# A change to a kernel

A Trainium2 kernel in raw Bass for eight cores. Each change is traced through the code before it is run; then its result is given, and at the end why.

## The inputs

From the reference program:

~~~python
kernel_name = 'mk_prb_d1_jaxref_2048_7d9f79'
def setup_inputs(seed: int = 0):
    np.random.seed(seed)
    _w = jnp.asarray
    def _L0_attn_setup():
        import jax, jax.numpy as jnp
        import numpy as np
        C = 8.0
        B, S, D = (4, 4096, 2048)
        key = jax.random.key(seed)
        k1, k2, k3, k4 = jax.random.split(key, 4)
        x = jax.random.normal(k1, (B, S, D), dtype=jnp.float32)
        std = 1.0 / np.sqrt(D)
        Wa = jax.random.normal(k2, (D, D), dtype=jnp.float32) * std
        Wx = jax.random.normal(k3, (D, D), dtype=jnp.float32) * std
        ba = jnp.zeros((D,), dtype=jnp.float32)
        bx = jnp.zeros((D,), dtype=jnp.float32)
        u = jax.random.uniform(k4, (D,), minval=0.9, maxval=0.999, dtype=jnp.float32)
        Lam = -jnp.log(u ** (-1.0 / C) - 1.0)
        return {'x': x, 'Wa': Wa, 'Wx': Wx, 'ba': ba, 'bx': bx, 'Lam': Lam}
    _L0_attn_in = _L0_attn_setup()
    def _L0_ffn_setup():
        import jax, jax.numpy as jnp
        import numpy as np
        RANK = 64
        SCALING = 1.0 / RANK
        TEMPERATURE = 1.0
        key = jax.random.key(seed)
        k_x, k_a, k_b, k_w = jax.random.split(key, 4)
        B_, S, D = (4, 2048, 2048)
        E, R, O = (8, RANK, 2048)
        x = jax.random.normal(k_x, (B_, S, D), dtype=jnp.float32)
        A = jax.random.normal(k_a, (E, R, D), dtype=jnp.float32) * (1.0 / np.sqrt(D))
        Bw = jax.random.normal(k_b, (E, O, R), dtype=jnp.float32) * 0.02
        Wr = jax.random.normal(k_w, (E, D), dtype=jnp.float32) * (1.0 / np.sqrt(D))
        br = jnp.zeros((E,), dtype=jnp.float32)
        return {'x': x, 'A': A, 'B': Bw, 'Wr': Wr, 'br': br}
    _L0_ffn_in = _L0_ffn_setup()
    _d = {
        "L0_attn_x": _L0_attn_in["x"],
        "L0_attn_Wa": _L0_attn_in["Wa"],
        "L0_attn_Wx": _L0_attn_in["Wx"],
        "L0_attn_ba": _L0_attn_in["ba"],
        "L0_attn_bx": _L0_attn_in["bx"],
        "L0_attn_Lam": _L0_attn_in["Lam"],
        "L0_ffn_A": _L0_ffn_in["A"],
        "L0_ffn_B": _L0_ffn_in["B"],
        "L0_ffn_Wr": _L0_ffn_in["Wr"],
        "L0_ffn_br": _L0_ffn_in["br"],
    }
    _x0 = _d["L0_attn_x"]
    _d["L0_attn_x"] = jax.random.normal(jax.random.fold_in(jax.random.key(seed), 1), (8, 2048, 2048), dtype=_x0.dtype)
    del _x0
    return _d
~~~

## The kernel

This version passes the check below. Parts that the changes do not touch are left out, as marked.

~~~python
import numpy as np
from contextlib import ExitStack
import concourse.bass as bass
import concourse.mybir as mybir
from concourse.bass_utils import run_bass_kernel_spmd
F32 = mybir.dt.float32
BF16 = mybir.dt.bfloat16
F16 = mybir.dt.float16
AF = mybir.ActivationFunctionType
ALU = mybir.AluOpType
AX = mybir.AxisListType.X
S = 2048
D = 2048
EPS = 1e-5
XS = 128.0
class Sem:
    def __init__(self, handle, name, marks, known):
        self.h = handle
        self.n = 0
        self.known = known
        self.at = marks.setdefault(name, {})
    def up(self, *key, by=1):
        self.n += by
        self.at[key] = self.n
        return self.h
    def __getitem__(self, key):
        key = key if isinstance(key, tuple) else (key,)
        return self, self.at[key] if self.known else self.at.get(key, 0)
class Eng:
    def __init__(self, e):
        self.e = e
        self.met = {}
    def wait_ge(self, *marks):
        for sem, v in marks:
            if self.met.get(id(sem), 0) < v:
                self.met[id(sem)] = v
                self.e.wait_ge(sem.h, v)
UNITS = 16
NR = 4
LA = 3
EU = (-2, -1)
XCOMBO = {"P1": 0, "P6": 1, "P7": 2, "P4": 3, "P2": 4, "P5": 5, "P3": 6}
SOURCE = {"P1": "A11", "P2": "A12", "P6": "S2", "P5": "S1", "P7": "S3",
          "P3": "S4", "P4": "A22"}
XD, WB, YB0 = 16, 6, 7
EORD = (("P5", "P6", "P7", "P3", "P4"), ("P6", "P5", "P7", "P3", "P4"))
MADE = {"T3": (2, 1, 0), "X3": (3, 4, 1)}
def items():
    out = [(0, u, n) for n in ("P1", "P2") for u in EU]
    for c in range(2):
        out += [(c, u, n) for n in EORD[c] for u in EU]
        out += [(c, 0, "P1"), (c, 0, "P2")]
        for u in range(UNITS):
            y, last = u % 2 == 1, u == UNITS - 1
            out.append((c, u, "P6"))
            out += [(c, u, "H0")] if y else []
            out.append((c, u, "P5"))
# ... lines 58 to 70 left out
ITEMS = items()
NP = len(ITEMS)
AT = {it: q for q, it in enumerate(ITEMS)}
# ... lines 74 to 82 left out
        r = {"A11": r["A11"], "A12": r["S2"], "A21": r["A22"], "A22": r["S1"],
             "S1": r["A21"], "S2": r["A12"]}
        for u in range(UNITS):
            out[c, u] = r
            if u < UNITS - 1:
                r = {"A11": r["S1"], "A12": r["A11"], "A21": r["A21"],
                     "A22": r["S2"], "S1": r["A12"], "S2": r["A22"]}
    for p in out.values():
        p["S3"], p["S4"] = p["A21"], p["A12"]
    return out
ROLE = roles()
GATED = [(0, 0), (0, 1), (1, 0), (1, 1), (0, 2), (0, 3), (1, 2), (1, 3)]
SPLITS = ((0, (0, 4)), (3, (6,)), (0, (5, 3)), (2, (2, 1)))
def extras():
    before, after = {}, {}
    def put(where, q, *step):
        where.setdefault(q, []).append(step)
    for c in range(2):
        put(before, AT[c, -1, "P7"], "router", c, 0)
        put(before, AT[c, -1, "P3"], "gates", c, 0)
        put(before, AT[c, -2, "P4"], "router", c, 1)
        q = AT[c, 0, "P1"]
        put(before, q, "gates", c, 1)
        for n in range(8):
            put(after, q + n - 1, "rows", c, n)
            put(before, q + n, "gated", c, n)
        for hp in range(8):
            put(after, AT[c, 2 * hp, "P2"], "bt load", c, hp)
    q = AT[0, 1, "P1"]
    for n in range(32):
        put(before, q + n * 6 // 7, "later load", n)
        put(after, q + n * 6 // 7 + 1, "later sum", n)
    put(after, q + 28, "roots")
    for hh, q in ((0, q + 29), (1, q + 79)):
        put(after, q, "diagonals", hh)
        put(before, q + 1, "spread", hh, 0)
        put(before, q + 2, "spread", hh, 1)
        put(before, q + 3, "land", 8 * hh)
        for kt in range(8):
            r, s = q + 5 + 6 * kt, 8 * hh + kt
            for k in range(4):
                put(after, r + k, "build", s, k)
            put(before, r + 2, "keep", s, 0)
            put(before, r + 2, "keep", s, 1)
            put(before, r + 4, "keep", s, 2)
            put(before, r + 4, "keep", s, 3)
            if kt < 7:
                put(before, r + 4, "land", s + 1)
    last = UNITS - 1
    for name, parts in (("P1", ((0, 0),)), ("P2", ((4, 0),)), ("P6", ((1, 0), (1, 1))),
                        ("P5", ((5, 0),)), ("H1", ((0, 1), (5, 1))), ("P7", ((2, 0), (2, 1))),
                        ("H2", ((4, 1),)), ("P3", ((6, 0), (6, 1))), ("P4", ((3, 0), (3, 1)))):
        for j, h in parts:
            put(after, AT[0, last, name] + 1, "reload", j, h)
    return before, after
def plan():
    steps = []
    add = steps.append
    before, after = extras()
    def item(q):
        add(("combine", q + LA + 1))
        steps.extend(before.get(q, ()))
        add(("product", q))
        add(("prep", q + LA))
        steps.extend(after.get(q, ()))
        add(("post", q))
    add(("constants",))
    for tb in range(2):
        for n in range(XD):
            add(("x load", tb, n))
    for name in ("A11", "A12"):
        for u in EU:
            add(("load", 0, u, name))
    for u in EU:
        for name in ("A21", "A22"):
            add(("load", 0, u, name))
    for n in range(XD):
        add(("mean", 0, n))
    add(("mean out", 0))
    for n in range(XD):
        add(("centre", 0, n))
    add(("scale", 0))
    for n in range(XD):
        add(("mean", 1, n))
    for kt in range(8):
        add(("norm", 0, kt))
        add(("split", 0, kt))
        if kt == 3:
            add(("mean out", 1))
    add(("prep", 0))
    for n in range(XD):
# ... lines 174 to 177 left out
    for kt in range(8):
# ... lines 179 to 185 left out
    for kt in range(8):
# ... lines 187 to 198 left out
    for kt in range(8):
# ... lines 200 to 211 left out
    for kt in range(8):
# ... lines 213 to 219 left out
    add(("post", 5))
    for q in range(6, NP):
        item(q)
    return steps
def program(marks, known):
    nc = bass.Bass("TRN2", target_bir_lowering=False)
    def din(name, shape, dt=F32):
        return nc.dram_tensor(name, shape, dt, kind="ExternalInput").ap()
    xin = din("x", [S, D])
    xT = din("xT", [D, S])
    wu = din("wu", [18, 4, 128, 1024])
    btu = din("btu", [16, 128, 512])
# ... lines 232 to 239 left out
    out = nc.dram_tensor("out", [D, S], F32, kind="ExternalOutput").ap()
    hgd = nc.dram_tensor("hgd", [2, 4, 128, 2048], BF16, kind="Internal").ap()
    xd = nc.dram_tensor("xd", [7, 128, 8, 2, 512], F16, kind="Internal").ap()
    top = ExitStack()
    def sem(name):
        return Sem(top.enter_context(nc.semaphore(name)), name, marks, known)
    def sb(name, shape, dt=F32):
        return top.enter_context(nc.sbuf_tensor(name, shape, dt))
# ... lines 248 to 275 left out
    ring = [sb(f"ring{j}", [128, 2048], BF16) for j in range(NR)]
# ... lines 277 to 281 left out
    bank = [top.enter_context(nc.psum_tensor(f"pb{j}", [128, 512], F32))
# ... lines 283 to 290 left out
    land_in = [sem(f"land_in{j}") for j in range(2)]
# ... lines 292 to 294 left out
    hg_in = [sem(f"hg_in{j}") for j in range(NR)]
    hg_out = [sem(f"hg_out{j}") for j in range(2)]
    y_out = [sem(f"y_out{j}") for j in range(4)]
    pe_stat, pe_made, pe_spread, pe_gate, pe_prod, pe_y = (
        sem(n) for n in ("pe_stat", "pe_made", "pe_spread", "pe_gate", "pe_prod", "pe_y"))
    act_x, act_g, act_w, act_r = (sem(n) for n in ("act_x", "act_g", "act_w", "act_r"))
    pool_x, pool_g, pool_w = (sem(n) for n in ("pool_x", "pool_g", "pool_w"))
# ... lines 302 to 304 left out
    def ks(kt):
        return slice(kt * 128, kt * 128 + 128)
    def tcols(c, tb):
        return slice(c * 1024 + tb * 512, c * 1024 + tb * 512 + 512)
    def half(t, j):
        return t[:, j * 512:j * 512 + 512]
    def xc(j, kt, lo=False):
        o = kt * 1024 + (512 if lo else 0)
        return xs[j][:, o:o + 512]
    def x32(j, kt):
        return xs[j][:, kt * 1024:kt * 1024 + 1024].bitcast(F32)
    def source(tb, n):
        return ch[n][:] if tb else x32(1 if n < 8 else 3, n % 8)
    wb = [w[:] for w in wf] + [aux[:], btb[:].bitcast(F32)]
    auxh = [half(aux, o) for o in range(2)]
    T = [half(pa, i) for i in range(5)]
    BMT = T[0]
    DIAG = [[pa[:, 512 + 512 * w + 128 * i:640 + 512 * w + 128 * i] for i in range(4)]
            for w in range(2)]
    LT = [pa[:, 512 + 256 * i:768 + 256 * i] for i in range(4)]
    PAIR = [pa[:, 1536 + 512 * i:2048 + 512 * i].bitcast(F16).rearrange(
        "p (s w n) -> p s w n", s=2, w=2) for i in range(2)]
    sign16 = T[4].bitcast(BF16)
    SIGN = {1: sign16[:, 256:384], -1: sign16[:, 384:512]}
    MB, VB, TMPB = (4, 6), (5, 7), (4, 6, 5)
    MEAN = [half(ring[3][:].bitcast(F32), tb) for tb in range(2)]
    RB, GB = (4, 5), (6, 7)
    C_, SCB, YB = 3, 2, (4, 5, 6, 7)
    S1B, S2B, XSB = ch[0], ch[1], ch[13]
    AB, IB, SB = [ch[j] for j in (2, 3, 4, 5)], [ch[j] for j in (6, 6, 7, 8)], ch[9:13]
    HT = {(0, 0): T[0], (1, 0): T[1], (0, 1): T[2], (1, 1): T[3], (2, 1): ch[6][:],
          (3, 1): ch[7][:], (2, 0): ch[8][:], (3, 0): ch[9][:]}
    LG, GX = (ch[10], ch[11]), (ch[12], ch[13])
    SG = [ch[14][:].bitcast(BF16), ch[15][:].bitcast(BF16)]
    def rt(c, hp, blk):
        j = blk if c or hp == 7 else blk % 2
        return (ch[14][:], ch[15][:], T[3], T[4])[j], rt_in[j]
    def rt_before(c, hp, blk):
        if hp == 0 and c == 0:
            return gating_done(0)
        if hp == 0:
            return gating_done(1)
        if c == 0 and hp == 7 and blk >= 2:
            return kept(15)
        return (dve_r["out", c, hp - 1, blk if c else 2 + blk % 2],)
    def wr_view(o):
        return bass.AP(wrhl, o, [[512, 128], [32, 16], [1, 8]])
    wr_src = bass.AP(pa, 4 * 512, [[2816, 128], [8, 16], [1, 8]])
    def tiles(first, step, n=2):
        return bass.AP(pa, 512 + 256 * first, [[2816, 128], [256 * step, n], [1, 256]])
    all_tiles = bass.AP(pa, 512, [[2816, 128], [512, 2], [256, 2], [1, 256]])
    all_means = bass.AP(pa, 0, [[2816, 128], [256, 2], [0, 2], [1, 256]])
    all_scales = bass.AP(bank[SCB], 0, [[512, 128], [256, 2], [0, 2], [1, 256]])
    def split_source(m):
        first, slots = SPLITS[m]
        return tiles(first, 1, len(slots))
    def split_into(m, w):
        return PAIR[m % 2][:, 0:len(SPLITS[m][1]), w, :]
    def kept(s):
        return [pair_out[m % 2][n][s, m] for m in (2, 3) for n in range(2)]
    def g4(t):
        return bass.AP(t, 0, [[32, 128], [8, 4], [1, 8]])
    def g4b(t):
        return bass.AP(t, 0, [[4, 128], [1, 4], [0, 8]])
    def g4s(t, o):
        return bass.AP(t, o, [[32, 128], [8, 4]])
    def hilo(q):
        r = ring[q % NR]
        return r[:, 0:1024], r[:, 1024:2048]
    def split_of(c, j, kt):
        if c:
            return (slot_in[j][kt // 4][j],)
        by_dve = j in (2, 3) or (j == 6 and kt % 2)
        return act_x["hi", j, kt], (dve_x if by_dve else pool_x)["lo", j, kt]
    def centred(tb, n):
        return (pool_x if n % 3 == 2 else dve_x)["centred", tb, n]
    def split_tile(j, kt):
        return {0: (source(0, kt), dve_x["norm", 0, kt]),
                4: (source(0, kt + 8), dve_x["norm", 0, kt + 8]),
                6: (source(1, kt + 8), dve_x["norm", 1, kt + 8]),
                5: (source(1, kt), dve_x["first T1", kt]), 1: (source(1, kt), dve_x["first T2", kt])}[j]
    def weight_of(q):
        return act_w["hi", q], pool_w["lo", q]
    def used(q):
        return (pe_y if ITEMS[q][2][0] == "H" else pe_prod)[q]
    def gating_done(c):
        return (act_g["hi", c, 7], pool_g["lo", c, 7], hg_out[0][c, 6], hg_out[1][c, 7],
                pe_gate["rows", c, 7], dve_g["gated", c, 7])
    def before(c, hp):
        return (c, hp - 1) if hp else (c - 1, 7)
    def weight_source(c, u, name):
        src = SOURCE[name]
        if src[0] == "A":
            again = u < 0 and src == "A22"
            return (wb_in[ROLE[c, u][src]]["again" if again else src, c, u],)
        return (dve_w[src, c, u],)
    NAME = {j: name for name, j in XCOMBO.items()}
    def sync_program(sync):
        q = Eng(sync)
        def load(c, u, name, key=None):
            r = ROLE[c, u][name]
            blk = ("A11", "A12", "A21", "A22").index(name)
            sync.dma_start(wb[r], wu[u + 2, blk]).then_inc(
                wb_in[r].up(key or name, c, u, by=16), 16)
        def residual(c, hp, blk):
            t, t_in = rt(c, hp, blk)
            sync.dma_start(t, xT[ks(hp + 8 * (blk // 2)), tcols(c, blk % 2)]).then_inc(
                t_in.up(c, hp, blk, by=16), 16)
        def store(c, hp, blk):
            q.wait_ge(dve_r["out", c, hp, blk])
            sync.dma_start(out[ks(hp + 8 * (blk // 2)), tcols(c, blk % 2)],
                           SB[blk][:]).then_inc(y_out[blk].up(c, hp, by=16), 16)
        def prep(i):
            if i >= NP:
                return
            c, u, name = ITEMS[i]
            n, last = u + 1, u == UNITS - 1
            if u < 0:
                if name == "P5":
                    q.wait_ge(*weight_of(i), dve_w["S2", c, u])
                    load(c, u, "A22", "again")
                elif name == "P7":
                    q.wait_ge(*weight_of(i))
                    load(c, 0, "A21" if n == 0 else "A12")
                elif name == "P3" and n < 0:
                    q.wait_ge(*weight_of(i))
                    load(c, 0, "A22")
                elif name == "P3":
                    q.wait_ge(*weight_of(AT[c, -1, "P6"]), dve_w["S4", c, -1])
                    load(c, 0, "A11")
            elif last and c == 1:
                return
            elif name == "P2" and last:
                q.wait_ge(act_w["bt", c, 7, 1], pool_w["bt", c, 7, 1])
                load(1, -2, "A11")
            elif name == "P5":
                q.wait_ge(*weight_of(i))
                load(1, -2, "A12") if last else load(c, n, "A11")
            elif name == "P7":
                q.wait_ge(dve_w["S3", c, u], dve_w["S2", c, u], *weight_of(AT[c, u, "P1"]))
                load(1, -1, "A11") if last else load(c, n, "A12")
                q.wait_ge(*weight_of(i))
                load(1, -1, "A12") if last else load(c, n, "A21")
            elif name == "P3":
                q.wait_ge(dve_w["S4", c, u], *weight_of(AT[c, u, "P6"]))
                load(1, -2, "A21") if last else load(c, n, "A22")
                if last:
                    q.wait_ge(*weight_of(i))
                    load(1, -2, "A22")
            elif name == "P4" and last:
                q.wait_ge(*weight_of(i))
                load(1, -1, "A21")
        def post(i):
            c, u, name = ITEMS[i]
            hp, last = u // 2, u == UNITS - 1
            if u < 0:
                return
            if u % 2 == 0 and hp > 0:
                if name == "P2" and c == 0:
                    for blk in (2, 3):
                        q.wait_ge(dve_r["out", c, hp - 1, blk - 2])
                        residual(c, hp - 1, blk)
                elif name == "P6":
                    store(c, hp - 1, 0)
                    store(c, hp - 1, 1)
                elif name == "P7":
                    store(c, hp - 1, 2)
                elif name == "P3":
                    store(c, hp - 1, 3)
            elif u % 2 == 1 and name == "P6":
                for blk in range(4 if c else 2):
                    q.wait_ge(*rt_before(c, hp, blk))
                    residual(c, hp, blk)
            elif u % 2 == 1 and name == "H3" and last and c == 0:
                q.wait_ge(used(i))
                load(1, -1, "A22")
                for blk in (2, 3):
                    q.wait_ge(*rt_before(c, hp, blk))
                    residual(c, hp, blk)
            elif name == "P4" and last:
                for blk in range(4):
                    store(c, hp, blk)
        for step in steps:
            k, a = step[0], step[1:]
            if k == "constants":
                sync.dma_start(ones[:], on_d).then_inc(cst_in.up("ones", by=16), 16)
            elif k == "x load":
                tb, n = a
                sync.dma_start(source(tb, n), xT[ks(n), tcols(0, tb)]).then_inc(
                    x_in[tb][n].up("x", by=16), 16)
            elif k == "load":
                load(*a)
            elif k == "keep":
                s, m = a
                hh, kt, slots = s // 8, s % 8, SPLITS[m][1]
                q.wait_ge(act_x["pair", s, m], pool_x["pair", s, m])
                for n, j in enumerate(slots):
                    sync.dma_start(xd[j, :, kt, :, hh * 256:hh * 256 + 256],
                                   PAIR[m % 2][:, n]).then_inc(
                        pair_out[m % 2][n].up(s, m, by=16), 16)
            elif k == "reload":
                j, h = a
# ... lines 507 to 510 left out
                sync.dma_start(xs[j][:, h * 4096:h * 4096 + 4096],
                               xd[j, :, h * 4:h * 4 + 4].rearrange("p k w n -> p (k w n)")
                               ).then_inc(slot_in[j][h].up(j, by=16), 16)
            elif k == "bt load":
                c, hp = a
                for o in range(2):
                    if hp == 0:
                        q.wait_ge(*weight_of(AT[c, -2, "P6"]), dve_w["S4", c, -2])
                    else:
                        q.wait_ge(act_w["bt", c, hp - 1, o], pool_w["bt", c, hp - 1, o])
                    sync.dma_start(auxh[o], btu[hp + 8 * o]).then_inc(
                        bt_in[o].up("bt", c, hp, by=16), 16)
            elif k == "prep":
                prep(*a)
            elif k == "post":
                post(*a)
        for blk in range(4):
            q.wait_ge(y_out[blk][1, 7])
        q.wait_ge(hg_out[0][1, 6], hg_out[1][1, 7])
    def tensor_program(tensor):
        q = Eng(tensor)
# ... lines 532 to 547 left out
        def y(i):
            c, u, name = ITEMS[i]
            hp, kb = u // 2, int(name[1])
            hi, lo = hilo(i)
            q.wait_ge(hg_in[i % NR][i])
            for o in range(2):
                bh = btb[:, o * 1024 + kb * 128:o * 1024 + kb * 128 + 128]
                bl = btb[:, o * 1024 + 512 + kb * 128:o * 1024 + 512 + kb * 128 + 128]
                q.wait_ge(act_w["bt", c, hp, o], pool_w["bt", c, hp, o])
                for tb in range(2):
                    blk = 2 * o + tb
                    if kb == 0 and hp > 0:
                        q.wait_ge(dve_r["y", c, hp - 1, blk])
                    elif kb == 0:
                        q.wait_ge((act_g["logits", c, 0], act_g["logits", c, 1],
                                   dve_g["gated", c, 6], dve_g["gated", c, 7])[blk])
                    mh, ml = half(hi, tb), half(lo, tb)
                    for n, (w, m) in enumerate(((bh, mh), (bh, ml), (bl, mh))):
                        mm = tensor.matmul(bank[YB[blk]][:], w, m,
                                           start=(kb == 0 and n == 0), stop=(kb == 3 and n == 2),
                                           skip_group_check=True)
                    if kb == 3:
                        mm.then_inc(pe_y.up("y", c, hp, blk), 1)
            if kb == 3:
                pe_y.at[i,] = pe_y.n
            else:
                mm.then_inc(pe_y.up(i), 1)
        def bank_before(c, u, name):
            if name == "P6":
                return act_r["copy", c, u, "P1"]
            if name == "P7":
                return act_r["copy", c, u, "P6"]
            if name == "P4":
                return act_r["copy", c, u, "P7"]
# ... lines 582 to 594 left out
        def product(i):
            c, u, name = ITEMS[i]
            if name[0] == "H":
                return y(i)
            hi, lo = hilo(i)
            odd = u % 2
            other = C_ if u >= 0 else 2 + odd
            b, start, stop = {"P1": (odd, True, False), "P6": (odd, False, False),
                              "P7": (odd, False, False), "P4": (odd, False, True),
                              "P2": (other, True, True), "P5": (other, True, False),
# ... lines 605 to 619 left out
        for step in steps:
# ... lines 621 to 634 left out
            elif k == "made":
# ... lines 636 to 642 left out
                for src, sign in ((plus, 1), (minus, -1)):
                    q.wait_ge(*split_of(0, src, kt))
                    for lo in (False, True):
                        mm = tensor.matmul(bank[b][:], SIGN[sign], xc(src, kt, lo),
# ... lines 647 to 651 left out
            elif k == "spread":
                hh, w = a
                q.wait_ge(dve_x["diagonals", hh], cst_in["ones"])
                if w:
                    q.wait_ge(act_x["spread", hh])
                else:
                    q.wait_ge(dve_x["n", 7] if hh else dve_r["add", 0, -2, "P3"])
                for i in range(4):
                    mm = tensor.matmul(bank[SCB][:, ks(i)], ones[:], DIAG[w][i],
                                       start=True, stop=True, skip_group_check=True)
                mm.then_inc(pe_spread.up(hh, w), 1)
            elif k == "router":
                router(*a)
# ... lines 665 to 683 left out
    def scalar_program(scalar):
        q = Eng(scalar)
        def split(j, kt, src):
            scalar.activation(xc(j, kt), src, AF.Copy).then_inc(
                act_x.up("hi", j, kt), 1)
        def sig(c, u, blk, src, bias, ht):
            dst = (IB if u % 2 else AB)[blk]
            scalar.activation(dst[:], src, AF.Sigmoid, bias=bias[:, ht:ht + 1],
                              scale=1.0 / XS).then_inc(act_r.up("sig", c, u, blk), 1)
# ... lines 693 to 716 left out
        def post(i):
# ... lines 718 to 728 left out
            if isx and name == "P2":
                for blk in range(4):
                    q.wait_ge(act_r["exp", c, hp, blk])
                    if hp > 0 or c:
                        q.wait_ge(y_out[blk][before(c, hp)])
                    if hp == 0:
                        q.wait_ge(*gating_done(c))
                    scalar.activation(SB[blk][:], AB[blk][:], AF.Square).then_inc(
                        act_r.up("square", c, hp, blk), 1)
            if isx and name == "P6":
                for blk in range(4):
                    q.wait_ge(act_r["square", c, hp, blk])
# ... lines 741 to 751 left out
            if not isx and name in ("P5", "P3"):
                o = int(name == "P3")
                q.wait_ge(bt_in[o]["bt", c, hp])
                if hp > 0:
# ... lines 756 to 760 left out
            if name == "P4":
                q.wait_ge(pe_prod[i])
                if hp > 0 or c:
                    q.wait_ge(dve_r["scan", *before(c, hp), 2])
                if isx and hp == 0:
                    q.wait_ge(*gating_done(c))
                sig(c, u, 2, bank[u % 2][:], bias, h2)
            if not isx and name == "P4":
                for blk, ht in ((0, h1), (3, h2), (1, h1), (2, h2)):
                    q.wait_ge(act_r["sig", c, u, blk], act_x["decay"])
                    scalar.activation(AB[blk][:], AB[blk][:], AF.Exp,
                                      scale=cng[:, ht:ht + 1]).then_inc(
                        act_r.up("exp", c, hp, blk), 1)
        def pair(s, m):
            q.wait_ge(dve_x[("n", s) if m < 2 else ("X3", s)])
            if m > 1:
                q.wait_ge(*[pair_out[m % 2][n][s, m - 2] for n in range(len(SPLITS[m - 2][1]))])
            elif s:
                q.wait_ge(*[pair_out[m][n][s - 1, m + 2] for n in range(2)])
            scalar.activation(split_into(m, 0), split_source(m), AF.Copy).then_inc(
                act_x.up("pair", s, m), 1)
        made = 0
        for step in steps:
            k, a = step[0], step[1:]
            if k == "constants":
                scalar.dma_start(T[4][:, 0:128], wr_d).then_inc(wr_in.up("wr", by=16), 16)
                for t, d, name in ((lam, lam_d, 0), (selr, sel_d, 0), (brb, brb_d, 0),
                                   (ba, ba_d, 0), (bx, bx_d, 0), (ident, id_d, "ident")):
                    scalar.dma_start(t[:], d).then_inc(id_in.up(name, by=16), 16)
                q.wait_ge(id_in["ident"])
                scalar.activation(cng[:], lam[:], AF.Exp, scale=-1.0).then_inc(act_x.up("e"), 1)
# ... lines 792 to 818 left out
            elif k == "split":
                j, kt = a
                src, mark = split_tile(j, kt)
                q.wait_ge(mark)
                if j == 1:
                    q.wait_ge(*split_of(0, 0, kt))
                split(j, kt, src)
            elif k == "made":
                name, kt = a
                j = MADE[name][0]
                q.wait_ge(pe_made[name, kt])
                if name == "X3":
                    q.wait_ge(*split_of(0, 4, kt))
                split(j, kt, bank[TMPB[made % 3]][:])
                made += 1
            elif k == "roots":
                q.wait_ge(dve_s["aggr", 7])
                for hh in range(2):
                    var = bass.AP(mv, 4 * hh + 1, [[16, 128], [8, 2], [2, 2]])
                    scalar.activation(bass.AP(sd, 4 * hh, [[8, 128], [2, 2], [1, 2]]), var,
                                      AF.Sqrt, bias=epsb[:, 0:1]).then_inc(act_x.up("sd", hh), 1)
            elif k == "spread":
                hh, w = a
                if w == 0:
                    q.wait_ge(pe_spread[hh, 0])
                    if hh:
                        q.wait_ge(dve_x["n", 7])
                    scalar.activation(BMT, bank[SCB][:], AF.Copy).then_inc(
                        act_x.up("spread", hh), 1)
            elif k == "later load":
                n = a[0]
                if n >= 5:
                    q.wait_ge(dve_s["later", n - 5])
                elif n < 4:
                    q.wait_ge(act_g["hi", 0, n], pool_g["lo", 0, n])
                else:
                    q.wait_ge(pe_made["X3", 7])
                row = 1024 + n // 4 * 128
                scalar.dma_start(T[n % 5], xin[row:row + 128, n % 4 * 512:n % 4 * 512 + 512]
                               ).then_inc(st_in[n % 5].up("later", n, by=16), 16)
            elif k == "land":
                s = a[0]
                hh, kt = s // 8, s % 8
                if kt == 0:
                    q.wait_ge(pe_spread[hh, 1])
                else:
                    q.wait_ge(*[done["pair", s - 1, m] for m in (2, 3)
                                for done in (act_x, pool_x)])
                for tb in range(2):
                    col = 1024 + tb * 512 + hh * 256
                    src = xT[:, col:col + 256].rearrange("(h k p) n -> k p h n", h=2, k=8)
                    scalar.dma_start(tiles(2 * tb, 1), src[kt]).then_inc(
                        land_in[tb].up("land", s, by=16), 16)
            elif k == "build":
                s, kk = a
                if kk == 1:
                    pair(s, 0)
                    pair(s, 1)
                elif kk == 3:
                    pair(s, 2)
                    pair(s, 3)
            elif k == "router":
                c, tb = a
                q.wait_ge(pe_gate["router", c, tb])
                if c:
                    q.wait_ge(y_out[1 + tb][0, 7])
                else:
                    q.wait_ge(*split_of(0, 3, 7))
                scalar.activation(LG[tb][:], bank[RB[tb]][:], AF.Copy).then_inc(
                    act_g.up("logits", c, tb), 1)
            elif k == "gates":
                q.wait_ge(dve_g["ls", *a])
                scalar.activation(g_ex[:], g_ls[:], AF.Exp).then_inc(act_g.up("exp", *a), 1)
            elif k == "gated":
                c, n = a
                tb, kb = GATED[n]
                sg = SG[n % 2]
                q.wait_ge(dve_g["gated", c, n])
                if n >= 2:
                    q.wait_ge(hg_out[n % 2][c, n - 2])
                elif c:
                    q.wait_ge(dve_r["out", 0, 7, n])
                else:
                    q.wait_ge(*split_of(0, 3, 7))
                scalar.activation(half(sg, 0), HT[kb, tb], AF.Copy).then_inc(
                    act_g.up("hi", c, n), 1)
                q.wait_ge(act_g["hi", c, n], pool_g["lo", c, n])
                o = hgd[c, kb].rearrange("p (w t n) -> p w t n", w=2, t=2)[:, :, tb, :]
                scalar.dma_start(o, sg.rearrange("p (w n) -> p w n", w=2)).then_inc(
                    hg_out[n % 2].up(c, n, by=16), 16)
            elif k == "prep":
                i = a[0]
                if i >= NP:
                    continue
                c, u, name = ITEMS[i]
                if i >= NR:
                    q.wait_ge(used(i - NR))
                if name[0] == "H":
                    kb = int(name[1])
                    q.wait_ge(*[hg_out[m % 2][c, m] for m in range(8) if GATED[m][1] == kb])
                    scalar.dma_start(ring[i % NR][:], hgd[c, kb]).then_inc(
                        hg_in[i % NR].up(i, by=16), 16)
                    continue
                q.wait_ge(*weight_source(c, u, name))
                scalar.activation(hilo(i)[0], wb[ROLE[c, u][SOURCE[name]]], AF.Copy).then_inc(
                    act_w.up("hi", i), 1)
            elif k == "post":
                post(*a)
    def vector_program(vector):
        q = Eng(vector)
        def add(i):
            c, u, name = ITEMS[i]
            if u < 0:
                e = u + 2
                t = {"P2": T[e], "P7": ch[6 + e][:], "P3": T[2 + e]}[name]
                q.wait_ge(pe_prod[AT[c, u, "P5"] if name == "P7" else i],
                          act_r["copy", c, u, {"P2": "P1", "P7": "P7", "P3": "P6"}[name]])
                vector.tensor_tensor(t, t, bank[2 + e][:], ALU.add).then_inc(
                    dve_r.up("add", c, u, name), 1)
                return
            isx = u % 2
            s, b, blk = {"P2": (S1B, C_, 0), "P7": (S1B, C_, 3), "P3": (S2B, C_, 1)}[name]
            dst = (IB if isx else AB)[blk]
            hp = u // 2
            q.wait_ge(pe_prod[AT[c, u, "P5"] if name == "P7" else i],
                      act_r["copy", c, u, {"P2": "P1", "P7": "P7", "P3": "P6"}[name]])
            if isx and hp == 0:
                q.wait_ge(*gating_done(c))
            if isx and name == "P3":
                q.wait_ge(dve_r["scan", c, hp, 0])
            elif hp > 0 or c:
                q.wait_ge(dve_r["scan", *before(c, hp), 1 if isx and name == "P2" else blk])
            vector.tensor_tensor(dst[:], s[:], bank[b][:], ALU.add).then_inc(
                dve_r.up("add", c, u, name), 1)
# ... lines 953 to 997 left out
        def finish(c, hp, blk):
            sf = SB[blk]
            t, t_in = rt(c, hp, blk)
            q.wait_ge(pe_y["y", c, hp, blk], dve_r["scan", c, hp, blk | 1])
            if blk % 2 and c == 0:
                q.wait_ge(dve_r["carry", hp + 8 * (blk // 2)])
            vector.tensor_tensor(sf[:], sf[:], bank[YB[blk]][:], ALU.add).then_inc(
                dve_r.up("y", c, hp, blk), 1)
            q.wait_ge(dve_r["y", c, hp, blk], t_in[c, hp, blk])
            vector.tensor_tensor(sf[:], sf[:], t, ALU.add).then_inc(
                dve_r.up("out", c, hp, blk), 1)
        def post(i):
            c, u, name = ITEMS[i]
            hp, isx = u // 2, u % 2
            if u < 0:
                if name in ("P2", "P7", "P3"):
                    add(i)
            elif not isx:
# ... lines 1016 to 1019 left out
                if name == "P2":
                    scan(c, hp - 1, 2)
                    finish(c, hp - 1, 0)
                    finish(c, hp - 1, 1)
                elif name == "P6":
                    scan(c, hp - 1, 3)
                elif name == "P5":
# ... lines 1027 to 1031 left out
            elif name[0] == "H":
                scaled_x(c, hp, int(name[1]))
            elif name == "P5":
                scan(c, hp, 0)
# ... lines 1036 to 1044 left out
        def sum1(c, u):
            r = ROLE[c, u]
            q.wait_ge(wb_in[r["A21"]]["A21", c, u], wb_in[r["A22"]]["A22", c, u])
            vector.tensor_tensor(wb[r["S1"]], wb[r["A21"]], wb[r["A22"]], ALU.add).then_inc(
                dve_w.up("S1", c, u), 1)
        def sum3(c, u):
            r = ROLE[c, u]
            q.wait_ge(dve_w["S1", c, u], wb_in[r["A11"]]["A11", c, u])
            vector.tensor_tensor(wb[r["S3"]], wb[r["A11"]], wb[r["A21"]], ALU.subtract).then_inc(
                dve_w.up("S3", c, u), 1)
# ... lines 1055 to 1085 left out
        def build(s, kk):
            if kk == 0:
                hh = s // 8
                q.wait_ge(land_in[0]["land", s], land_in[1]["land", s], act_x["spread", hh])
                vector.tensor_tensor(all_tiles, all_tiles, all_means, ALU.subtract).then_inc(
                    dve_x.up("c", s), 1)
                q.wait_ge(dve_x["c", s], pe_spread[hh, 1])
                vector.tensor_tensor(all_tiles, all_tiles, all_scales, ALU.mult).then_inc(
                    dve_x.up("n", s), 1)
            elif kk == 2:
                q.wait_ge(dve_x["n", s], act_x["pair", s, 0], pool_x["pair", s, 0])
                vector.tensor_tensor(tiles(0, 2), tiles(2, 1), tiles(0, 2), ALU.subtract
                                     ).then_inc(dve_x.up("T1 T3", s), 1)
                q.wait_ge(dve_x["T1 T3", s], act_x["pair", s, 1], pool_x["pair", s, 1])
                vector.tensor_tensor(LT[3], LT[3], LT[0], ALU.subtract).then_inc(
                    dve_x.up("T2", s), 1)
                q.wait_ge(dve_x["T2", s])
                vector.tensor_tensor(LT[1], LT[1], LT[3], ALU.subtract).then_inc(
                    dve_x.up("X3", s), 1)
        def stats(tile, piece, src, *key):
            if piece == 0 and tile:
                q.wait_ge(dve_s["aggr", tile - 1])
            vector.bn_stats(st6[:, 6 * piece:6 * piece + 6], src).then_inc(dve_s.up(*key), 1)
            if piece == 3:
                q.wait_ge(dve_s[key])
                vector.bn_aggr(mv[:, 2 * tile:2 * tile + 2], st6[:]).then_inc(
                    dve_s.up("aggr", tile), 1)
        made = 0
        for step in steps:
# ... lines 1115 to 1159 left out
            elif k == "made":
# ... lines 1161 to 1167 left out
                made += 1
            elif k == "later sum":
                n = a[0]
                q.wait_ge(st_in[n % 5]["later", n])
                stats(n // 4, n % 4, T[n % 5], "later", n)
            elif k == "diagonals":
                hh = a[0]
                if hh:
                    q.wait_ge(*[done["pair", 7, m] for m in (2, 3) for done in (act_x, pool_x)])
                else:
                    q.wait_ge(act_x["sd", 1])
# ... lines 1179 to 1193 left out
            elif k == "rows":
                c, n = a
                tb, kb = GATED[n]
                gv = bass.AP(g_g[tb], 2 * kb, [[32, 128], [8, 4], [1, 2], [0, 64]])
                q.wait_ge(dve_g["gates", c, tb])
                if n > 1:
# ... lines 1200 to 1206 left out
            elif k == "gated":
                c, n = a
                tb, kb = GATED[n]
                u, name = ((-2, "P2"), (-1, "P2"), (-2, "P3"), (-1, "P3"), (-2, "P4"), (-1, "P4"),
                           (-2, "P7"), (-1, "P7"))[n]
                q.wait_ge(act_r["copy", c, u, "P4"] if name == "P4" else dve_r["add", c, u, name])
                q.wait_ge(pe_gate["rows", c, n])
                vector.tensor_tensor(HT[kb, tb], HT[kb, tb], bank[GB[n % 2]][:], ALU.mult
                                     ).then_inc(dve_g.up("gated", c, n), 1)
            elif k == "first sums":
# ... lines 1217 to 1255 left out
            dve_g.up("c", c, tb), 1)
        q.wait_ge(dve_g["c", c, tb])
        vector.scalar_tensor_tensor(g_g[tb][:], g_pr[:], 1.0 / (64.0 * XS), g_c1[:], ALU.mult,
                                    ALU.mult).then_inc(dve_g.up("gates", c, tb), 1)
    def pool_program(pool):
        q = Eng(pool)
        def less(dst, src, hi, mark, *key_of):
            pool.tensor_tensor(dst, src, hi, ALU.subtract).then_inc(mark.up(*key_of), 1)
        for step in steps:
            k, a = step[0], step[1:]
            if k == "mean out":
                tb = a[0]
                q.wait_ge(act_x["mean", tb])
                for n in range(2, XD, 3):
                    v = source(tb, n)
                    less(v, v, MEAN[tb], pool_x, "centred", tb, n)
            elif k == "split":
                j, kt = a
                if j == 6 and kt % 2:
                    continue
                q.wait_ge(act_x["hi", j, kt])
                if j == 1:
                    q.wait_ge(*split_of(0, 0, kt))
                less(xc(j, kt, True), split_tile(j, kt)[0], xc(j, kt), pool_x, "lo", j, kt)
            elif k == "build":
                s, kk = a
                for m in {1: (0, 1), 3: (2, 3)}.get(kk, ()):
                    q.wait_ge(act_x["pair", s, m])
                    less(split_into(m, 1), split_source(m), split_into(m, 0), pool_x,
                         "pair", s, m)
            elif k == "gated":
                c, n = a
                tb, kb = GATED[n]
                sg = SG[n % 2]
                q.wait_ge(act_g["hi", c, n])
                if n >= 2:
                    q.wait_ge(hg_out[n % 2][c, n - 2])
                less(half(sg, 1), HT[kb, tb], half(sg, 0), pool_g, "lo", c, n)
            elif k == "prep":
                i = a[0]
                if i >= NP or ITEMS[i][2][0] == "H":
                    continue
                c, u, name = ITEMS[i]
                hi, lo = hilo(i)
                q.wait_ge(*weight_source(c, u, name), act_w["hi", i])
                if i >= NR:
                    q.wait_ge(used(i - NR))
                less(lo, wb[ROLE[c, u][SOURCE[name]]], hi, pool_w, "lo", i)
            elif k == "post":
                c, u, name = ITEMS[a[0]]
                hp = u // 2
                if u >= 0 and u % 2 == 0 and name in ("P5", "P3"):
                    o = int(name == "P3")
                    hi = btb[:, o * 1024:o * 1024 + 512]
                    lo = btb[:, o * 1024 + 512:o * 1024 + 1024]
                    q.wait_ge(act_w["bt", c, hp, o])
                    less(lo, auxh[o], hi, pool_w, "bt", c, hp, o)
    with nc.Block("all") as blk:
        @blk.sync
        def _(sync):
            sync_program(sync)
        @blk.tensor
        def _(tensor):
            tensor_program(tensor)
        @blk.scalar
        def _(scalar):
            scalar_program(scalar)
        @blk.vector
        def _(vector):
            vector_program(vector)
        @blk.gpsimd
        def _(gpsimd):
            pool_program(gpsimd)
    top.close()
    return nc
def build_nc():
    marks = {}
    program(marks, False)
    return program(marks, True)
def _prep_shared(inputs):
# ... lines 1336 to 1338 left out
    A = np.asarray(inputs["L0_ffn_A"], f32)
    B = np.asarray(inputs["L0_ffn_B"], f32)
# ... lines 1341 to 1344 left out
    br = np.asarray(inputs["L0_ffn_br"], f32)
    def tiles(W):
        v = W.reshape(2, -1, 128, 2, 8, 128)
        return v.transpose(1, 0, 3, 5, 4, 2).reshape(-1, 4, 128, 1024)
    gates = np.stack([tiles(Wa), tiles(Wx)], axis=1).reshape(16, 4, 128, 1024)
    wu = np.concatenate([tiles(A.reshape(512, D)), gates])
    bt = B.transpose(0, 2, 1).reshape(4, 128, 16, 128)
    selr = np.zeros((128, 8), f32)
# ... lines 1353 to 1355 left out
    return {
# ... lines 1357 to 1363 left out
        "brb": np.ascontiguousarray(np.tile(br.reshape(1, 8), (128, 4))),
# ... lines 1365 to 1368 left out
def kernel(**inputs):
    x = np.asarray(inputs["L0_attn_x"], np.float32)
    shared = _prep_shared(inputs)
    nc = build_nc()
    in_maps = [dict(shared, x=np.ascontiguousarray(x[c]),
                    xT=np.ascontiguousarray(x[c].T)) for c in range(8)]
    res = run_bass_kernel_spmd(nc, in_maps, core_ids=list(range(8)))
    outp = np.empty((8, S, D), np.float32)
    for c, r in enumerate(res.results):
        outp[c] = np.asarray(r["out"]).T
    return outp
~~~

## The check

Each version is built for the chip and then run in the instruction-level simulator with its race detector on. The run must end, and the outputs must be finite and agree with the reference within bounds. A version can fail by a data race, a semaphore race, a deadlock, NaN or inf, wrong values, a read of memory that it has not written, or a refusal by the build. The simulator fills memory that was never written with NaN and refuses most reads of bytes that still belong to an earlier tile.

## Change 1, to the kernel above

~~~diff
--- before.py
+++ after.py
@@ -110,16 +110,16 @@
             put(after, AT[c, 2 * hp, "P2"], "bt load", c, hp)
     q = AT[0, 1, "P1"]
     for n in range(32):
-        put(before, q + n * 6 // 7, "later load", n)
-        put(after, q + n * 6 // 7 + 1, "later sum", n)
-    put(after, q + 28, "roots")
-    for hh, q in ((0, q + 29), (1, q + 79)):
+        put(before, q + n * 3 // 4 - 1, "later load", n)
+        put(after, q + n * 3 // 4 + 1, "later sum", n)
+    put(after, q + 25, "roots")
+    for hh, q in ((0, q + 26), (1, q + 77)):
         put(after, q, "diagonals", hh)
-        put(before, q + 1, "spread", hh, 0)
-        put(before, q + 2, "spread", hh, 1)
-        put(before, q + 3, "land", 8 * hh)
+        put(before, q + 2, "spread", hh, 0)
+        put(before, q + 3, "spread", hh, 1)
+        put(before, q + 4, "land", 8 * hh)
         for kt in range(8):
-            r, s = q + 5 + 6 * kt, 8 * hh + kt
+            r, s = q + 6 + 6 * kt, 8 * hh + kt
             for k in range(4):
                 put(after, r + k, "build", s, k)
             put(before, r + 2, "keep", s, 0)
@@ -127,7 +127,7 @@
             put(before, r + 4, "keep", s, 2)
             put(before, r + 4, "keep", s, 3)
             if kt < 7:
-                put(before, r + 4, "land", s + 1)
+                put(after, r + 3, "land", s + 1)
     last = UNITS - 1
     for name, parts in (("P1", ((0, 0),)), ("P2", ((4, 0),)), ("P6", ((1, 0), (1, 1))),
                         ("P5", ((5, 0),)), ("H1", ((0, 1), (5, 1))), ("P7", ((2, 0), (2, 1))),
@@ -140,6 +140,7 @@
     add = steps.append
     before, after = extras()
     def item(q):
+        add(("fetch", q + LA))
         add(("combine", q + LA + 1))
         steps.extend(before.get(q, ()))
         add(("product", q))
@@ -471,7 +472,7 @@
                     store(c, hp - 1, 2)
                 elif name == "P3":
                     store(c, hp - 1, 3)
-            elif u % 2 == 1 and name == "P6":
+            elif u % 2 == 1 and name == "P7":
                 for blk in range(4 if c else 2):
                     q.wait_ge(*rt_before(c, hp, blk))
                     residual(c, hp, blk)
@@ -856,19 +857,6 @@
                 row = 1024 + n // 4 * 128
                 scalar.dma_start(T[n % 5], xin[row:row + 128, n % 4 * 512:n % 4 * 512 + 512]
                                ).then_inc(st_in[n % 5].up("later", n, by=16), 16)
-            elif k == "land":
-                s = a[0]
-                hh, kt = s // 8, s % 8
-                if kt == 0:
-                    q.wait_ge(pe_spread[hh, 1])
-                else:
-                    q.wait_ge(*[done["pair", s - 1, m] for m in (2, 3)
-                                for done in (act_x, pool_x)])
-                for tb in range(2):
-                    col = 1024 + tb * 512 + hh * 256
-                    src = xT[:, col:col + 256].rearrange("(h k p) n -> k p h n", h=2, k=8)
-                    scalar.dma_start(tiles(2 * tb, 1), src[kt]).then_inc(
-                        land_in[tb].up("land", s, by=16), 16)
             elif k == "build":
                 s, kk = a
                 if kk == 1:
@@ -914,10 +902,6 @@
                 if i >= NR:
                     q.wait_ge(used(i - NR))
                 if name[0] == "H":
-                    kb = int(name[1])
-                    q.wait_ge(*[hg_out[m % 2][c, m] for m in range(8) if GATED[m][1] == kb])
-                    scalar.dma_start(ring[i % NR][:], hgd[c, kb]).then_inc(
-                        hg_in[i % NR].up(i, by=16), 16)
                     continue
                 q.wait_ge(*weight_source(c, u, name))
                 scalar.activation(hilo(i)[0], wb[ROLE[c, u][SOURCE[name]]], AF.Copy).then_inc(
@@ -1283,6 +1267,19 @@
                     q.wait_ge(act_x["pair", s, m])
                     less(split_into(m, 1), split_source(m), split_into(m, 0), pool_x,
                          "pair", s, m)
+            elif k == "land":
+                s = a[0]
+                hh, kt = s // 8, s % 8
+                if kt == 0:
+                    q.wait_ge(pe_spread[hh, 1])
+                else:
+                    q.wait_ge(*[done["pair", s - 1, m] for m in (2, 3)
+                                for done in (act_x, pool_x)])
+                for tb in range(2):
+                    col = 1024 + tb * 512 + hh * 256
+                    src = xT[:, col:col + 256].rearrange("(h k p) n -> k p h n", h=2, k=8)
+                    pool.dma_start(tiles(2 * tb, 1), src[kt]).then_inc(
+                        land_in[tb].up("land", s, by=16), 16)
             elif k == "gated":
                 c, n = a
                 tb, kb = GATED[n]
@@ -1291,6 +1288,15 @@
                 if n >= 2:
                     q.wait_ge(hg_out[n % 2][c, n - 2])
                 less(half(sg, 1), HT[kb, tb], half(sg, 0), pool_g, "lo", c, n)
+            elif k == "fetch":
+                i = a[0]
+                if i >= NP or ITEMS[i][2][0] != "H":
+                    continue
+                c, kb = ITEMS[i][0], int(ITEMS[i][2][1])
+                q.wait_ge(used(i - NR))
+                q.wait_ge(*[hg_out[m % 2][c, m] for m in range(8) if GATED[m][1] == kb])
+                pool.dma_start(ring[i % NR][:], hgd[c, kb]).then_inc(
+                    hg_in[i % NR].up(i, by=16), 16)
             elif k == "prep":
                 i = a[0]
                 if i >= NP or ITEMS[i][2][0] == "H":
~~~

### Trace

1. Hunks in order.
- `extras`: "later load"/"later sum" move to a 3/4 slope, load one item sooner; "roots" to q+25; hh anchors become q+26 and q+77; spread, land and build offsets grow by one; the next "land" moves from `before r+4` to `after r+3`. Touches T[0..4], DIAG, LT, PAIR, bank 2, st_in, land_in.
- `plan.item`: a new first step ("fetch", q+LA).
- `sync_program.post`: odd-unit residual loads move from P6 to P7 (rt tiles, rt_in).
- `scalar_program`: "land" goes, and so does the H branch's DMA with its hg_out waits.
- `pool_program`: "land" and "fetch" arrive (land_in, hg_in, ring, hgd).

2. Later loads, with f(n) = 3n//4: load n is before q+f-1, sum n after q+f+1. n=0 and 1 load before q-1, n=2 before q, n=3 before q+1, n=4 before q+2, n=31 before q+22. Could a load wait on a sum that its own queue position precedes? Load n≥5 does `q.wait_ge(dve_s["later", n - 5])`. n=5: load before q+2, sum 0 after q+1. n=9: load before q+5, sum 4 after q+4. n=13: before q+8, sum 8 after q+7. A shift of five raises f by at least 3, so the sum is always at least one item earlier. No cycle.

3. Are the first four targets free one item sooner? T[0], T[1], T[2], T[3] are HT[0,0], HT[1,0], HT[0,1], HT[1,1], and GATED 0..3 names them in that order. The load waits for `act_g["hi", 0, n], pool_g["lo", 0, n]`, the last readers. Gated n sits at AT[0,0,"P1"]+n; between that item and q lie at least P1, P2, P6 and P5 of unit 0, so gated 0 and 1 come before q-1 and gated 2 and 3 before their loads. T[4] waits `pe_made["X3", 7]`, the last use of SIGN. Ordered.

4. Sum 31 is after q+24, roots after q+25 with `dve_s["aggr", 7]`, diagonals(0) after q+26 with `act_x["sd", 1]`. Spread(0,0) is before q+28, spread(0,1) before q+29, land 0 before q+30, build(0,0) after q+32. Each waits on an earlier mark. The body of diagonals is partly left out; its opening wait lines are printed.

5. Seam at hh=1: r for kt=7, hh=0 is q+26+6+42 = q+74, so build(7,3) is after q+77, where diagonals(1) also sits. Which is listed first? The hh=0 loop puts its builds before the hh=1 iteration puts diagonals, so build(7,3) precedes it. Diagonals(1) waits for pairs (7,2) and (7,3) of both engines, so DIAG, which covers the LT columns 512..1535, is overwritten only after its readers.

6. Bank 2 holds the scales until build(15,0), after q+77+6+42 = q+125; formerly q+126. PE overwrites it for hh=1 only after `dve_x["n", 7]`, and the second-block entry items that also use bank 2 come after unit 15. Keep(15,*) ends before q+129, formerly q+130, so reload and `kept(15)` gain room. Lines 507-510 (waits of reload) are left out. The margin is not reduced.

7. Land on Pool. For s=0 the wait is `pe_spread[hh, 1]`: PE has read DIAG. For s=1: `done["pair", 0, m]` for m in (2, 3) on act_x and pool_x. Are pairs 0 and 1 covered too? Both marks lie lower on the same counters, and each engine emitted them earlier. DVE's in-place writes: pairs 2 and 3 on ScalarE wait `dve_x["X3", s]`, whose chain follows T1 T3 and T2. So every accessor of the four LT tiles has finished. The list at item r+3 holds build(s,3) before land(s+1), so Pool has issued its own pairs before waiting on them; waiting by semaphore also covers the Q7 cores' lack of mutual order.

8. Could Pool block there for ever? ScalarE's pair(s,2) waits `pair_out[..][s, 0]` from keep before r+2, on sync, which waits only pairs 0 and 1, issued after r+1. X3 comes from build(s,2), after r+2. All earlier. Land 15 follows build(14,3) likewise; land 8 is before q+81, spread(1,1) before q+80.

9. land_in[tb]: one DMA per s and per semaphore; DVE waits land s before subtracting, and land s+1 is issued only after that chain. One DMA in flight per semaphore, full 16 counted. The operands are unchanged: 128 partitions in dim 0, float32 to float32; the Trainium skill's DMA page ties only casts, accumulates and transposes to a particular generator, so a plain copy from GpSimd is legal. Two runs per partition is a few hundred descriptors.

10. Fetch of i = q+3 at the head of item q. Waits: `used(i - NR)` = used(q-1), then hg_out. Product q-1 was emitted one item earlier with weights prepared before it, so the wait points backwards. Ring slot i%4 was last filled for item i-4 and read by PE; used(i-4) closes both the old ScalarE/Pool writes and the PE read. ScalarE's `prep` and Pool's `prep` (or `fetch`, for an H item) of the next occupant wait used(i).

11. Data of fetch: H0 needs GATED m=0,2; H1 m=1,3; H2 m=4,6; H3 m=5,7. Gated 7 sits at P1(u=0)+7, and fetch now precedes `before` steps. H0 of unit 1 needs nothing later than gated 2. H3 follows at least P6, H0, P5, H1, P7, H2 of unit 1, after all of unit 0, so its fetch is past item +7. Some lines of items are left out, but the lead of three items does not reach back that far.
hg_out[0] at mark (c,2) cannot be filled by m=4: ScalarE waits `hg_out[n % 2][c, n - 2]` before issuing it. The wait covers the full DRAM write of hgd, as the Trainium skill's DMA page asks for a DMA reading what another wrote.

12. hg_in[j]: a later fetch into slot j waits a PE item no earlier than the previous H there, and PE waited `hg_in[i % NR][i]` before that item. Increments are ordered with waits. The dtype is bf16 both sides, shape [128, 2048].

13. Removed ScalarE waits on hg_out: does anything there lean on them? `Eng.met` is recomputed when the program is emitted, so gating_done re-emits its own hg_out waits, and SG reuse has the n-2 wait. `used(i-NR)` stays before `continue`.

14. Residuals at odd P7. For c=0, hp=7, blk 2,3 still load at H3, into T[3] and T[4] with their own rt_in; for c=0 and hp below 7, blk 2,3 load at the next even P2, after the odd P7, so rt_in values for the shared tiles keep their order. In the last unit finish needs pe_y of H3. No consumer precedes the load in plan order, so no ring forms.

15. Weighing: nothing found breaks. The riskiest new access is the Pool DMA into ring[i%NR], closed by `q.wait_ge(used(i - NR))`; next is land's DMA over LT, closed by the pair waits. What remains open is the unseen bodies, mainly the reload waits and diagonals. The forecast is a pass.

Verdict before the run: it passes the check (chance of passing: 85 in 100).

### Result

The version passed the check.

## Why change 1 passed

A near version deadlocked:

~~~text
DeadlockException: Deadlock detected!
simulate(): machine quiescent with 5 timeline(s) still parked — deadlock:
  Core 0: SP waits for an instruction of its own.
  Core 0: SP is stuck at I-618 (EventSemaphore, just after kernel.py:512): pair_out0_0 (Sem154) is 496 and must be >= 512. SP I-625 (DMACopy, kernel.py:503) would add 16, but comes 7 instructions after this wait, on the same engine.
  Core 0: PE is stuck at I-5198 (EventSemaphore, just before kernel.py:615): slot_in0_1 (Sem159) is 0 and must be >= 16. SP I-639 (DMACopy, kernel.py:512) would add 16, but comes 21 instructions after I-618, where SP is stuck.
[cut]
~~~

From that version to this one:

~~~diff
--- before.py
+++ after.py
@@ -111,8 +111,8 @@
     q = AT[0, 1, "P1"]
     for n in range(32):
-        put(before, q + n * 6 // 7 - 1, "later load", n)
-        put(after, q + n * 6 // 7 + 1, "later sum", n)
-    put(after, q + 28, "roots")
-    for hh, q in ((0, q + 29), (1, q + 80)):
+        put(before, q + n * 3 // 4 - 1, "later load", n)
+        put(after, q + n * 3 // 4 + 1, "later sum", n)
+    put(after, q + 25, "roots")
+    for hh, q in ((0, q + 26), (1, q + 77)):
         put(after, q, "diagonals", hh)
         put(before, q + 2, "spread", hh, 0)
~~~

SP runs keeps and reloads from one program, so a reload whose wait needs a keep emitted later blocks SP for ever. This follows from the code; the message shows it.

`pair_out[0][0]` gains 16 from m=0 and 16 from m=2 per s, so it stands at 496 after keep(15, 0) and reaches 512 only at keep(15, 2). In the near version the second anchor is q+80: for kt=7, r = 80+6+42 = q+128, and `put(before, r + 4, "keep", s, 2)` falls before q+132. SP is stuck just after a reload DMA, wanting 512, with the keep's I-625 seven instructions behind. PE then starves on `slot_in0_1`, whose I-639 also follows I-618. Which reload is blocked is not named, and its wait lines are left out; one with h=1 is likely, since `xd[j, :, h * 4:h * 4 + 4]` then covers kt 4 to 7, and the keeps of s=15 write kt 7.

Here `(1, q + 77)` gives r = q+125 and that keep before q+129. The earlier passing kernel had 79+5+42 = q+126, so before q+130. The reload positions, tied to `AT[0, last, name] + 1`, did not move, so this version has one item more room than the passing kernel and three more than the near one. The 3/4 slope is what lets the anchors come early: sum 31 is after q+24, roots after q+25, diagonals after q+26.

The trace in hindsight. The forecast was right. Step 6 decided it: "Keep(15,*) ends before q+129, formerly q+130", hence no smaller margin for reload. That recounts correctly. Step 6 rested on the left-out reload waits and compared only with the kernel that passed; the near version's run shows that this margin was the real edge, while step 15 called the Pool ring DMA the riskiest access. Steps 3 and 11 used item distances from the partly left-out `items`. In the simulator the pass settles the open doubts over the reload waits and the diagonals body; nothing was run on a chip.

To carry over. When paced steps on one queue are shifted against steps pinned to fixed items, recompute the last producer's position (here keep(15, 2)) and compare it with the first pinned consumer that waits for it on that same queue.
